# A change to a kernel

A Trainium2 kernel in raw Bass. Each change is traced through the code before it is run; then its result is given, and at the end why.

## The kernel

This version passes the check below. Parts that the changes do not touch are left out, as marked.

~~~python
from contextlib import ExitStack
import concourse.bass as bass
from concourse import mybir
F32 = mybir.dt.float32
F32R = mybir.dt.float32r
I32 = mybir.dt.int32
U32 = mybir.dt.uint32
ALU = mybir.AluOpType
ACT = mybir.ActivationFunctionType
AX_X = mybir.AxisListType.X
P = 128
def spread(ap, axis, n):
    wide = ap.unsqueeze(axis)
    shape = list(wide.shape)
    shape[axis] = n
    return wide.broadcast_to(shape)
# ... lines 17 to 32 left out
class Order:
    def __init__(self, eng, sem):
        self.eng, self.sem, self.base, self.k, self.it, self.per = eng, sem, 0, 0, 0, 0
    def mark(self, ins):
        ins.then_inc(self.sem, 1)
        self.k += 1
        return ins
    def wait(self):
        self.eng.wait_ge(self.sem, self.it * self.per + (self.base + self.k))
    def trip(self, i, per):
# ... lines 43 to 45 left out
    def leave(self, trips):
        self.base, self.k, self.it, self.per = self.base + self.per * trips, 0, 0, 0
def metaformer(nc, x, conv_w, conv_b, moe_args, delta_args, out):
    B, C, H, W = x.shape
    L = H * W
    T = B * L
    NT = T // P
    CK = C // 2
    NG = conv_w.shape[0]
    GS = 4
    E = moe_args[0][0].shape[1]
# ... lines 57 to 62 stand in the diff
    AHEAD = 2
    LISTED = SLOT_TILES + AHEAD
    with ExitStack() as top:
        def sb(name, shape, dt=F32, ctx=top):
            return ctx.enter_context(nc.sbuf_tensor(name, shape, dt))
        def ps(name, shape, dt=F32, ctx=top):
            return ctx.enter_context(nc.psum_tensor(name, shape, dt))
        def sem(name):
            return top.enter_context(nc.semaphore(name))
# ... lines 72 to 76 left out
        ident = sb("ident", [P, P])
        ones = sb("ones", [P, P])
        before = sb("before", [P, P])
        mean_w = sb("mean_w", [CK, CK])
        zeros = sb("zeros", [P, C])
# ... lines 82 to 87 stand in the diff
        bn = sb("bn", [P, GS, 6])
        aggr = sb("aggr", [P, GS, 2])
        fence = sb("fence", [P, 1])
# ... lines 91 to 93 left out
        with ExitStack() as c, nc.Block() as block:
            iota_i = sb("iota_i", [P, P], I32, c)
            @block.gpsimd
            def _(pool):
                order = Order(pool, const_pool)
                order.mark(pool.memset(ident[:], 0.0))
                order.mark(pool.memset(before[:], 1.0))
                order.mark(pool.memset(ones[:], 1.0))
# ... lines 102 to 104 left out
                    order.mark(pool.memset(t[:], e))
                order.wait()
                order.mark(pool.affine_select(out=ident[:], in_=ident[:], compare_op=ALU.not_equal, fill=1.0,
# ... lines 108 to 113 stand in the diff
                    order.mark(pool.tensor_copy(dst[:], iota_i[:, 0:n]))
                    order.wait()
        STATS_MARKS = 2 * GS + 1
# ... lines 117 to 120 left out
        def dve_order(v):
            order = Order(v, dve)
            order.base = dve_marked[0]
            return order
        def dve_leaves(order):
            dve_marked[0] = order.base + order.k
        def group_stats(v, order, i):
# ... lines 128 to 130 left out
            order.wait()
# ... lines 132 to 134 left out
            order.wait()
            order.mark(v.tensor_copy(mu_var[:, bass.ds(i * GS, GS), :], aggr[:]))
        def deviations_act(act, e, lo, hi, times=1):
            deviations[0] += 1
            act.wait_ge(stats_ready, deviations[0])
            act.activation(rstd[:, lo:hi], mu_var[:, lo:hi, 1], ACT.Sqrt, bias=eps[e][:, 0:1]).then_inc(std_ready, 1)
            deviations[1] += times
        def stats_done(v, order):
            order.wait()
            v.nop().then_inc(stats_ready, 1)
        def invert_deviations(v, lo, hi, times=1):
# ... lines 146 to 153 left out
        class Gather:
            def __init__(self, n):
                self.gathered = [sem(f"gathered{u}_{n}") for u in range(4)]
# ... lines 157 to 159 left out
            def fetch(self, pool, i):
                for u in range(4):
                    pool.wait_ge(self.idx_set, i * 4 + (u + 1))
                    pool.nop(nofuse=True)
                    for k in range(2):
                        pool.indirect_dma_start(self.got[:, u, k, :], None, slot_out,
                                                bass.IndirectOffsetOnAxis(self.at_idx[:, u, k:k + 1], 0)).then_inc(self.gathered[u], 16)
# ... lines 167 to 169 left out
            def add(self, v, order, i, last, stats, first=False):
                for u in range(4):
                    at = bass.ds(i * 4 + u, 1)
                    v.wait_ge(self.gathered[u], i * 32 + 32)
                    order.mark(v.scalar_tensor_tensor(one(res, i * 4 + u), self.got[:, u, 0, :], prob[:, at, 0], one(res, i * 4 + u),
                                                      ALU.mult, ALU.add))
                    order.wait()
                    v.scalar_tensor_tensor(one(res, i * 4 + u), self.got[:, u, 1, :], prob[:, at, 1], one(res, i * 4 + u),
                                           ALU.mult, ALU.add).then_inc(self.added, 1)
# ... lines 179 to 181 left out
                if stats:
                    if not first:
                        order.wait()
                    if last:
                        v.wait_ge(self.added, i * 4 + 4)
                    group_stats(v, order, i)
        gathers = [Gather(n) for n in range(2)]
# ... lines 189 to 194 stand in the diff
            pick = sb(nm("pick"), [P, NT, 2, E], ctx=ctx)
            rank = sb(nm("rank"), [P, NT, 2], ctx=ctx)
            listed = sb(nm("listed"), [P, 2, LISTED], U32, ctx=ctx)
            Q = 4
            RING = 4
            with ExitStack() as rc:
# ... lines 201 to 218 left out
                base = sb(nm("base"), [P, E], ctx=rc)
# ... lines 220 to 230 left out
                scattered = [sem(nm(f"scattered{u}_")) for u in range(RING)]
                TRIPS = NT // (RING * Q)
                with nc.Block() as block:
                    @block.sync
                    def _(sp):
                        sp.dma_start(gate[:], gate_w.rearrange("(k c) e -> c k e", k=2)).then_inc(gate_in, 16)
                    @block.tensor
                    def _(pe):
# ... lines 239 to 251 left out
                        def body(i, first, last):
                            for u in range(RING):
# ... lines 254 to 256 left out
                                pe.matmul(psR[:, 0:Q * E], ones[:], carry[:, 0:Q, :].rearrange("p q e -> p (q e)"),
# ... lines 258 to 263 left out
                        repeat_to_last(pe, TRIPS, body)
                        pe.wait_ge(row_ready, RING * TRIPS)
# ... lines 266 to 271 stand in the diff
                            for u in range(RING):
                                act.wait_ge(xnT_psum, i * RING + (u + 1))
                                act.activation(xnT[:], psT[:], ACT.Copy).then_inc(xnT_ready, 1)
                        repeat(act, TRIPS, body)
# ... lines 276 to 278 left out
                    def _(pool):
                        def body(i):
                            for u in range(RING):
                                pool.wait_ge(row_ready, i * RING + (u + 1))
                                pool.nop(nofuse=True)
                                for q in range(Q):
                                    for k in range(2):
                                        pool.indirect_dma_start(
                                            expert_rows, bass.IndirectOffsetOnAxis(row[:, u, q, k:k + 1], 0),
# ... lines 288 to 293 left out
                        for u in range(RING):
                            pool.wait_ge(scattered[u], TRIPS * Q * 2 * 16)
                        pool.wait_ge(padded, E * 16 * (n + 1))
                    @block.vector
                    def _(v):
# ... lines 299 to 302 left out
                        def normalise(i, u, first):
                            at_ring, trip = u % RING, i + u // RING
                            if u >= RING or not first:
                                v.wait_ge(scattered[at_ring], trip * (Q * 2 * 16))
                            for q in range(Q):
                                tile = i * (RING * Q) + (u * Q + q)
                                at = bass.ds(tile, 1)
                                v.tensor_scalar(xn[:, at_ring, q, :], one(res, tile), mu_var[:, at, 0], rstd[:, at],
                                                ALU.subtract, ALU.mult).then_inc(xn_ready, 1)
                        def body(i, first, last):
                            order.trip(i, RING * (3 * Q + 11))
                            for u in range(RING):
# ... lines 315 to 320 left out
                                order.wait()
# ... lines 322 to 324 left out
                                order.wait()
# ... lines 326 to 328 left out
                                order.wait()
                                order.mark(v.tensor_copy(idf[:], idx[:, :, 0:2]))
                                order.wait()
# ... lines 332 to 335 left out
                                order.wait()
# ... lines 337 to 340 left out
                                order.wait()
                                for q in range(Q):
                                    order.mark(v.tensor_tensor(carry[:, q + 1, :], carry[:, q, :], taken[:, q, :], ALU.add))
                                    order.wait()
# ... lines 345 to 347 left out
                                order.wait()
                                order.mark(v.tensor_tensor(mine[:], spread(place[:], 2, 2), chosen, ALU.mult))
                                order.wait()
                                order.mark(v.tensor_reduce(rank[:, group, :], mine[:], AX_X, ALU.add))
                                order.wait()
                                order.mark(v.scalar_tensor_tensor(rowf[:], idf[:], float(REGION), rank[:, group, :],
                                                                  ALU.mult, ALU.add))
                                order.wait()
# ... lines 356 to 361 left out
                        def step(ins):
                            order.mark(ins)
                            order.wait()
                        v.tensor_tensor(ex[:], logits[:], best[:].broadcast_to([P, NT, E]),
                                        ALU.subtract).then_inc(exp_in, 1)
# ... lines 367 to 383 left out
                        step(v.tensor_reduce(lf[:, 0, :], past[:], AX_X, ALU.add))
                        step(v.tensor_tensor(skipped[:], past[:], spread(tiles[:], 1, LISTED), ALU.mult))
                        step(v.tensor_reduce(lf[:, 1, :], skipped[:], AX_X, ALU.add))
                        step(v.tensor_tensor(lf[:, 1, :], tile_no[:], lf[:, 1, :], ALU.subtract))
                        step(v.tensor_scalar(lf[:, 2, :], lf[:, 0, :], float(REGION // P), None, ALU.mult))
                        step(v.tensor_tensor(lf[:, 1, :], lf[:, 1, :], lf[:, 2, :], ALU.add))
                        step(v.tensor_scalar(lf[:, 3, :], lf[:, 0, :], float(E), None, ALU.is_lt))
                        step(v.tensor_tensor(lf[:, 0, :], lf[:, 0, :], lf[:, 3, :], ALU.mult))
                        step(v.tensor_tensor(lf[:, 1, :], lf[:, 1, :], lf[:, 3, :], ALU.mult))
                        step(v.tensor_copy(listed[:], lf[:, 0:2, :]))
                        v.wait_ge(exp_done, n + 1)
                        step(v.tensor_reduce(den[:], ex[:], AX_X, ALU.add))
                        step(v.reciprocal(den[:], den[:]))
                        step(v.tensor_tensor(wide[:].rearrange("p (t k) e -> p t k e", k=2), pick[:], spread(ex[:], 2, 2), ALU.mult))
                        step(v.tensor_reduce(prob[:].rearrange("p t k -> p (t k)"), wide[:], AX_X, ALU.add))
# ... lines 399 to 412 stand in the diff
                (x_lo_ready, split, xT_psum, xT_ready, up_psum, h_ready, hT_psum, hT_ready, y_psum, y_ready, ones_set) = [
                    sem(nm(s)) for s in ("x_lo_ready", "split", "xT_psum", "xT_ready", "up_psum", "h_ready", "hT_psum", "hT_ready", "y_psum",
                                         "y_ready", "ones_set")]
                x_in = [sem(nm(f"x_in{u}_")) for u in range(2)]
                y_out = [sem(nm(f"y_out{u}_")) for u in range(2)]
                TRIPS = SLOT_TILES // 2
                LAST = SLOT_TILES - 1
# ... lines 420 to 437 stand in the diff
                            sp.wait_ge(y_ready, tile + 1)
                            sp.nop(nofuse=True)
                            sp.dma_start(out_tiles[bass.ds(tile, 1), :, :].rearrange("t p c -> (t p) c"), y[:, u, :]).then_inc(y_out[u], 16)
                        def body(i):
                            for u in range(2):
                                sp.wait_ge(xT_psum, i * 2 + (u + 1))
                                load(i * 2 + (u + 2), u)
                                if later(i) or u:
                                    store(i * 2 + (u - 1), 1 - u)
                        repeat(sp, TRIPS, body)
# ... lines 448 to 484 stand in the diff
                            pe.wait_ge(h_ready, tile + 1)
                            if not first:
                                pe.wait_ge(hT_ready, tile)
                            for k in range(FK):
                                last = pe.transpose(psH[:, k // 3, (k % 3) * P:(k % 3 + 1) * P],
                                                    h[:, u, k * P:(k + 1) * P], ident[:])
                            last.then_inc(hT_psum, 1)
                        def down(tile, u, e, first=False):
# ... lines 493 to 495 left out
                            for k in range(FK):
                                last = pe.matmul(psY[:, 0:C], hT[:, u, k, :], w2[:, k, bass.ds(e, 1), :],
                                                 start=k == 0, stop=k == FK - 1)
                            last.then_inc(y_psum, 1)
                        def body(i):
                            for u in range(2):
# ... lines 502 to 508 stand in the diff
                        repeat(pe, TRIPS, body)
                        e = expert(LAST)
                        turn_hidden(LAST, 0)
                        down(LAST, 0, e)
                    @block.scalar
# ... lines 514 to 520 stand in the diff
                        turn(0, 0)
                        turn(1, 1)
                        hidden(0, 0)
                        def body(i):
                            for u in range(2):
                                act.wait_ge(up_psum, i * 2 + (u + 1))
                                turn(i * 2 + (u + 2), u)
                                hidden(i * 2 + (u + 1), 1 - u)
# ... lines 529 to 538 stand in the diff
                        x_rest(1, 1)
                        def copy_hidden(tile, u):
                            v.wait_ge(hT_psum, tile + 1)
                            v.tensor_copy(hT[:, u, :, :].rearrange("p (a b) t -> p a (b t)", a=2),
                                          psH[:, :, 0:FH]).then_inc(hT_ready, 1)
                        def add_bias(tile, u, stored):
                            e = v.value_load(listed[0:1, 0, bass.ds(tile, 1)], min_val=0, max_val=E - 1)
# ... lines 546 to 548 left out
                            v.tensor_tensor(y[:, u, :], psY[:, 0:C], b2[:, bass.ds(e, 1), :].rearrange("p o c -> p (o c)"), ALU.add).then_inc(y_ready, 1)
# ... lines 550 to 554 left out
                                add_bias(tile, u, i if later(i) else None)
                        repeat(v, TRIPS, body)
                        copy_hidden(LAST, 0)
# ... lines 558 to 564 stand in the diff
                gather = gathers[n]
                gather.buffers(sb(nm("got"), [P, 4, 2, C], ctx=gc), sb(nm("at_idx"), [P, 4, 2], U32, ctx=gc))
                added = gather.added
                tiles_here = NT // 2 if next_eps else NT
                oc = sb(nm("oc"), [CK, 2, 2, L], ctx=gc)
                ps_o = ps(nm("ps_o"), [CK, 2, 2, L], ctx=gc)
# ... lines 571 to 573 left out
                TRIPS = tiles_here // 4
                with nc.Block() as block:
                    @block.gpsimd
                    def _(pool):
                        repeat(pool, TRIPS, lambda i: gather.fetch(pool, i))
                    @block.vector
                    def _(v):
# ... lines 581 to 590 left out
                    if next_eps:
                        @block.scalar
                        def _(act):
                            deviations_act(act, next_eps, 0, tiles_here)
                    else:
                        @block.tensor
                        def _(pe):
# ... lines 598 to 607 left out
                        def _(act):
                            def body(i):
                                for b in range(2):
# ... lines 611 to 613 left out
                                    act.activation(oc[:, b, :, :], ps_o[:, b, :, :], ACT.Copy).then_inc(o_copied, 1)
                            repeat(act, TRIPS, body)
                        @block.sync
                        def _(sp):
# ... lines 618 to 625 left out
                            for b in range(2):
                                sp.wait_ge(o_out[b], 32 * TRIPS)
        def delta(ctx):
            wq, wk, wv, wb, wo = delta_args
            NH = wb.shape[1]
            D = C // NH
# ... lines 632 to 635 left out
            HC = NH // 2
# ... lines 637 to 687 left out
            kk_out = [sem(f"kk_out{u}_") for u in range(2)]
# ... lines 689 to 695 left out
            def expand_keys(eng, hb, k, c, ready):
                n = k * NC + c
                if n >= 4:
                    eng.wait_ge(S["kk_psum"], hb * (2 * NC) + (n - 3))
                eng.tensor_tensor(k_blk[:, n % 4, :, :].rearrange("c p (h t) -> c p h t", h=HC),
                                  spread(wqT[:, k, 8 * c:8 * c + 8, 0:K], 2, HC), spread(blocks[:], 1, 8),
                                  ALU.mult).then_inc(ready, 1)
# ... lines 703 to 715 left out
            with nc.Block() as block:
                @block.gpsimd
                def _(pool):
                    order = Order(pool, S["d_pool"])
                    order.mark(pool.memset(blocks[:], 1.0))
                    order.wait()
                    order.mark(pool.affine_select(out=blocks[:], in_=blocks[:], compare_op=ALU.is_ge, fill=0.0, base=0,
                                                  pattern=[[-D, HC], [0, D]], channel_multiplier=1))
                    order.wait()
                    pool.affine_select(out=blocks[:], in_=blocks[:], compare_op=ALU.is_ge, fill=0.0, base=D - 1,
                                       pattern=[[D, HC], [0, D]], channel_multiplier=-1).then_inc(S["d_blocks"], 1)
# ... lines 727 to 729 left out
                    with pool.Fori(0, HALVES) as hb:
# ... lines 731 to 745 left out
                        for f in range(2):
                            pool.affine_select(out=kp[:, f, K:X, :, :], in_=kp[:, f, K:X, :, :], compare_op=ALU.is_ge, fill=0.0, base=0,
                                               pattern=[[1, K], [0, HC], [-1, K]], channel_multiplier=0).then_inc(S["masked"], 1)
# ... lines 749 to 762 left out
                def _(sp):
# ... lines 764 to 772 left out
                    with sp.Fori(0, HALVES) as hb:
                        def key_rows(f, b, j, part):
                            lo = (2 * b + part) * CK
# ... lines 776 to 840 left out
                def _(pe):
                    pe.wait_ge(S["d_weights"], 16 * 5)
                    with pe.Fori(0, HALVES) as hb:
# ... lines 844 to 862 left out
                        for t in range(K):
# ... lines 864 to 868 left out
                            for x in range(2):
                                for k in range(2):
                                    lo = (1 - x) * C + k * CK
# ... lines 872 to 938 left out
                def _(act):
                    with act.Fori(0, HALVES) as hb:
# ... lines 941 to 968 left out
                        for f in range(2):
# ... lines 970 to 982 left out
                            with act.Fori(0, NCH // 2) as i:
                                for u in range(2):
                                    act.wait_ge(S["wq_free"], sc * (NCH + 2) + (i * 2 + (u + 1)))
                                    act.activation(wq_n[:, u, :, :], wqT[:, f, :, :].rearrange("c (b n) x -> c b n x", n=NCH)[:, :, bass.ds(i * 2 + u, 1), :].rearrange("c b o x -> c b (o x)"),
                                                   ACT.Copy).then_inc(S["wq_ready"], 1)
                        for t in range(K):
                            act.wait_ge(S["o_turned_d"], hb * K + (t + 1))
                            act.activation(oT[:, :, t::K], bank[0:CK, 6 + t % 2, 0:2 * P].rearrange("c (k p) -> c k p", k=2), ACT.Copy).then_inc(S["o_copied_d"], 1)
                    deviations_act(act, 1e-5, 0, NT)
                @block.vector
                def _(v):
# ... lines 994 to 996 left out
                    for hb in range(HALVES):
                        def step(ins):
                            order.mark(ins)
                            order.wait()
                        v.wait_ge(S["half_open"], hb + 1)
                        for g in range(4):
# ... lines 1003 to 1006 left out
                            for q in range(4):
                                tile = hb * HT + (4 * g + q)
                                v.tensor_scalar(tn[:, u, q, :], one(res, tile), mu_var[:, bass.ds(tile, 1), 0], rstd[:, bass.ds(tile, 1)],
                                                ALU.subtract, ALU.mult).then_inc(S["t_ready"], 1)
                            v.wait_ge(S["t_ready"], hb * 16 + (4 * g + 4))
                            four = res[:, bass.ds(hb * HT + 4 * g, 4), :]
                            v.tensor_tensor(four, four, tn[:, u, :, :], ALU.add).then_inc(S["t_added"], 1)
# ... lines 1014 to 1020 left out
                        for g in range(8):
                            if hb == 0 and g % 2 == 0:
                                i = HT // 4 + g // 2
                                order.wait()
# ... lines 1025 to 1033 left out
                        for g in range(4):
                            four = heads(qkv[:, 4 * g:4 * g + 4, 0:2 * C])
                            v.tensor_tensor(four, four, spread(ss[:, 4 * g:4 * g + 4, :], 3, D), ALU.mult).then_inc(S["norms"], 1)
# ... lines 1037 to 1049 left out
                        def solve_products(f, i):
                            order.wait()
# ... lines 1052 to 1056 left out
                        def solve_subtract(f, i):
                            order.wait()
                            order.mark(v.tensor_tensor(z[:, i, f * C:(f + 1) * C], z[:, i, f * C:(f + 1) * C], red[:], ALU.subtract))
                        def solve_sums(f, i):
                            order.wait()
                            solve_reduce(i, 0, HC)
                            solve_subtract(f, i)
                        def solve_own_sums(i):
                            order.wait()
# ... lines 1066 to 1070 left out
                        def out_products(f, m):
                            order.wait()
                            for i in range(2):
                                order.mark(out_product(v, f, m, i, 0, OUT_HEADS))
                        def out_sums(f, m):
                            pair = o_sys[:, 2 * m:2 * m + 2, f * CK:(f + 1) * CK]
                            order.wait()
                            v.wait_ge(S["pool_products"], hb * POOL_PRODUCTS + (K - SHARED + K - 1 + f * (K // 2) + m + 1))
                            order.mark(v.tensor_reduce(pair, tmp[:, 0:2 * CK * (2 * m + 2)].rearrange("p (i m j) -> p i m j", i=2, m=CK), AX_X, ALU.add))
                        def out_subtract(f, m):
                            pair = o_sys[:, 2 * m:2 * m + 2, f * CK:(f + 1) * CK]
                            order.wait()
                            v.tensor_tensor(pair, pair, uo_sys[:, f, K + 2 * m:K + 2 * m + 2, :], ALU.subtract).then_inc(S["o_ready"], 1)
                        def solved(f):
                            order.wait()
                            v.nop().then_inc(S["z_ready"], 1)
                        def scan(f, beside_update, between_states, beside_products):
# ... lines 1088 to 1091 left out
                            for n in range(NCH):
# ... lines 1093 to 1096 left out
                                for s in range(2):
                                    at = slice(64 * s, 64 * s + 64)
                                    v.wait_ge(S["ws_psum"], sc * (2 * NCH) + (2 * n + s + 1))
                                    v.tensor_tensor(uo[at, u, :, :], yk[at, u, :, 0:CK],
                                                    bank[at, 4 + s, 0:C].rearrange("x (b c) -> x b c", b=2), ALU.subtract).then_inc(S["uo_ready"], 1)
                                v.nop().then_inc(S["wq_free"], 1)
                                beside_update(n)
                                for s in range(2):
                                    v.wait_ge(S["s_psum"], sc * (2 * NCH) + (2 * n + s + 1))
                                    v.tensor_tensor(s_blk[:, 2 * s:2 * s + 2, f::2, :],
                                                    bank[0:CK, 2 * s:2 * s + 2, 0:4 * CK].rearrange("c j (g m) -> c j g m", g=4)[:, :, f::2, :],
                                                    spread(spread(blocks[:].rearrange("c h d -> c (h d)"), 1, 2), 1, 2), ALU.mult).then_inc(S["s_ready"], 1)
# ... lines 1109 to 1142 left out
                        for g in range(HT // GS):
                            for q in range(GS):
# ... lines 1145 to 1147 left out
                                v.tensor_tensor(one(res, tile), one(res, tile), bank[:, 4 + j % 2, 0:C], ALU.add).then_inc(S["y_added"], 1)
                            v.wait_ge(S["y_added"], hb * HT + (g + 1) * GS)
                            order.wait()
                            group_stats(v, order, hb * (HT // GS) + g)
                        order.wait()
                        v.nop().then_inc(S["half_open"], 1)
                    deviations_dve(v, order, 0, NT)
# ... lines 1155 to 1169 stand in the diff
            with ExitStack() as a:
                xc = sb("xc", [CK, 2, T], ctx=a)
                xn = sb("xn", [CK, 2, T], ctx=a)
                BLK = 512
                NB = T // BLK
                GRP = 4
                sq = sb("sq", [CK, 2, 2, BLK], ctx=a)
# ... lines 1177 to 1184 left out
                x_in = [sem(f"images_in{g}") for g in range(NB // 2)]
                def images_there(eng, i, q):
                    if not later(i):
                        if q % 2 == 0:
                            eng.wait_ge(x_in[q // 2], 32)
                    elif q == 0:
                        for g in range(GRP // 2, NB // 2):
                            eng.wait_ge(x_in[g], 32)
                w_raw_in = [sem(f"w_raw_in{u}") for u in range(2)]
                with ExitStack() as s1:
                    ps_mean = ps("ps_mean", [CK, GRP, BLK], ctx=s1)
                    ps_var = ps("ps_var", [CK, GRP, BLK], ctx=s1)
                    with nc.Block() as block:
                        @block.sync
                        def _(sp):
                            n_img = 2 * BLK // L
                            for g in range(NB // 2):
                                b = g * n_img
                                for k in range(2):
                                    sp.dma_start(xc[:, k, b * L:(b + n_img) * L].rearrange("c (b l) -> c b l", b=n_img),
                                                 x[b:b + n_img, k * CK:(k + 1) * CK, :, :].rearrange("b c h w -> c b (h w)")).then_inc(x_in[g], 16)
# ... lines 1206 to 1208 left out
                            for g in range(NB // 2):
                                sp.wait_ge(x_in[g], 32)
                            load_experts(sp, 0, w1, w2, b2, w_in)
                        @block.scalar
                        def _(act):
                            def body(i):
                                for q in range(GRP):
# ... lines 1216 to 1218 left out
                                    act.activation(sq[:, q % 2, :, :], xn[:, :, bass.ds((i * GRP + q) * BLK, BLK)], ACT.Square).then_inc(sq_ready, 1)
# ... lines 1220 to 1225 left out
                        def _(pool):
                            def body(i):
                                for q in range(GRP):
                                    at = bass.ds((i * GRP + q) * BLK, BLK)
                                    pool.wait_ge(rs_ready, i * GRP + (q + 1))
                                    pool.tensor_tensor(xn[:, :, at], xn[:, :, at], spread(sd[:, q % 2, :], 1, 2), ALU.mult).then_inc(normed, 1)
                            repeat(pool, NB // GRP, body)
                        @block.tensor
                        def _(pe):
# ... lines 1235 to 1250 left out
                        def _(v):
                            def body(i):
                                for q in range(GRP):
# ... lines 1254 to 1256 left out
                                    v.tensor_tensor(xn[:, :, at], xc[:, :, at], spread(ps_mean[:, q, :], 1, 2), ALU.subtract).then_inc(centred, 1)
# ... lines 1258 to 1262 left out
                with ExitStack() as s2:
# ... lines 1264 to 1268 left out
                    with nc.Block() as block:
                        @block.sync
                        def _(sp):
                            def body(i):
                                for j in range(GS):
# ... lines 1274 to 1276 left out
                                    sp.dma_start(w_raw[:, u, :, :], conv_w[bass.ds(i * GS + j, 1), :, :].rearrange("o (k p) c -> p (o k) c", k=2)).then_inc(w_raw_in[u], 16)
                            repeat(sp, GS, body)
                        @block.tensor
                        def _(pe):
# ... lines 1281 to 1308 left out
                        def _(act):
                            def body(i):
                                for j in range(GS):
# ... lines 1312 to 1314 left out
                                    act.activation(w_T[:, j % 2, :, :], ps_w[:, j % 2, 0:2 * C].rearrange("c (k o) -> c k o", k=2), ACT.Copy).then_inc(wT_ready, 1)
                            repeat(act, GS, body)
                        @block.vector
                        def _(v):
                            v.wait_ge(bias_in, 32)
                            def body(i):
                                for j in range(GS):
                                    v.wait_ge(conv_psum, i * GS + (j + 1))
                                    for o in range(2):
                                        v.scalar_tensor_tensor(
                                            places(xc, o, i, j), ps_c[:, j % 2, o * B * 16:(o + 1) * B * 16].rearrange("c (r w) -> c r w", w=W // GS),
                                            bias[:, o, bass.ds(i * GS + j, 1)], places(xc, o, i, j), ALU.add, ALU.add).then_inc(conv_done, 1)
                            repeat(v, GS, body)
                with ExitStack() as s3:
                    ps_t = ps("ps_t", [P, 4, 512], ctx=s3)
                    turned, copied = sem("turned"), sem("copied")
                    with nc.Block() as block:
                        @block.tensor
                        def _(pe):
# ... lines 1334 to 1340 left out
                        def _(v):
                            order = dve_order(v)
                            def body(i):
                                order.trip(i, STATS_MARKS)
                                v.wait_ge(copied, i * GS + GS)
                                if later(i):
                                    order.wait()
# ... lines 1348 to 1353 left out
                        def _(act):
                            def body(i):
                                for u in range(GS):
                                    act.wait_ge(turned, i * GS + (u + 1))
                                    act.activation(one(res, i * GS + u), ps_t[:, u, 0:C], ACT.Copy).then_inc(copied, 1)
                            repeat(act, NT // GS, body)
                            deviations_act(act, 1e-5, 0, NT)
            moe(0, ACT.Gelu, w1, w2, b2, w_in, LOADS, m0, None, 1e-6)
# ... lines 1362 to 1368 stand in the diff
            moe(1, ACT.Relu, w1, w2, b2, w_in, LOADS, m1, lambda eng: load_experts(eng, 1, w1, w2, b2, w_in), None)
_INS = ['x', 'L0_conv_Wg', 'L0_conv_bg', 'L0_ffn_gate_w', 'L0_ffn_w_up', 'L0_ffn_b_up', 'L0_ffn_w_down', 'L0_ffn_b_down',
# ... lines 1371 to 1391 left out
~~~

## The check

Each version is built for the chip and then run in the instruction-level simulator with its race detector on. The run must end, and the outputs must be finite and agree with the reference within bounds. A version can fail by a data race, a semaphore race, a deadlock, NaN or inf, wrong values, a read of memory that it has not written, or a refusal by the build. The simulator fills memory that was never written with NaN and refuses most reads of bytes that still belong to an earlier tile.

## Change 1, to the kernel above

~~~diff
--- before.py
+++ after.py
@@ -57,6 +57,7 @@
     FF = moe_args[0][1].shape[2]
     FK = FF // P
     FH = FF // 2
+    TAIL = C - P
     SLOT_TILES = 2 * NT + E - 1
     assert SLOT_TILES % 2 == 1
     REGION = T + P
@@ -82,6 +83,7 @@
         expert_no = sb("expert_no", [P, E])
         tile_no = sb("tile_no", [P, LISTED])
         lane_no = sb("lane_no", [P, 1])
+        has_hi = sb("has_hi", [P, 1])
         eps = {e: sb(f"eps{n}", [P, 1]) for n, e in enumerate((1e-5, 1e-6))}
         mu_var = sb("mu_var", [P, NT, 2])
         rstd = sb("rstd", [P, NT])
@@ -108,6 +110,10 @@
                                               base=0, pattern=[[-1, P]], channel_multiplier=1))
                 order.mark(pool.affine_select(out=before[:], in_=before[:], compare_op=ALU.is_gt, fill=0.0,
                                               base=0, pattern=[[1, P]], channel_multiplier=-1))
+                order.mark(pool.memset(has_hi[:], 1.0))
+                order.wait()
+                order.mark(pool.affine_select(out=has_hi[:], in_=has_hi[:], compare_op=ALU.not_equal, fill=0.0,
+                                              base=-TAIL, pattern=[[0, 1]], channel_multiplier=1))
                 for dst, n, step, mult in ((expert_no, E, 1, 0), (tile_no, LISTED, 1, 0), (lane_no, 1, 0, 1)):
                     order.mark(pool.iota(iota_i[:, 0:n], pattern=[[step, n]], base=0, channel_multiplier=mult))
                     order.wait()
@@ -189,6 +195,7 @@
         def moe(n, act_fn, w1, w2, b2, w_sem, w_full, ctx, load, next_eps):
             gate_w = moe_args[n][0]
             nm = lambda s: f"{s}{n}"
+            w1 = w1 + [sb(nm("w1_tail"), [TAIL + 2, E, FF], ctx=ctx)]
             gate = sb(nm("gate"), [CK, 2, E], ctx=ctx)
             logits = sb(nm("logits"), [P, NT, E], ctx=ctx)
             best = sb(nm("best"), [P, NT, 1], ctx=ctx)
@@ -266,6 +273,7 @@
                         pe.matmul(psR[:, 0:E], ones[:], carry[:, Q, :], start=True, stop=True).then_inc(total_psum, 1)
                     @block.scalar
                     def _(act):
+                        load_tail(act, n, w1[2], w_sem)
                         if load:
                             load(act)
                         def body(i):
@@ -399,14 +407,16 @@
                         step(v.tensor_tensor(prob[:], prob[:], spread(den[:], 2, 2), ALU.mult))
                         dve_leaves(order)
             with ExitStack() as tc:
-                xt = sb(nm("xt"), [P, 2, C], ctx=tc)
-                xT_hi = sb(nm("xT_hi"), [CK + 1, 2, 2, P], F32R, ctx=tc)
-                xT_lo = sb(nm("xT_lo"), [CK, 2, 2, P], F32R, ctx=tc)
-                w1_hi = sb(nm("w1_hi"), [CK + 1, 2, E, FF], F32R, ctx=tc)
+                xt = sb(nm("xt"), [P, 2, 2 * P], ctx=tc)
+                xT_hi = sb(nm("xT_hi"), [P, 2, 2, P], F32R, ctx=tc)
+                xT_lo = sb(nm("xT_lo"), [P, 2, P], F32R, ctx=tc)
+                xT_tail = sb(nm("xT_tail"), [TAIL + 2, 2, P], F32R, ctx=tc)
+                w1_hi = sb(nm("w1_hi"), [P, E, FF], F32R, ctx=tc)
+                tail_hi = sb(nm("tail_hi"), [TAIL + 2, FF], F32R, ctx=tc)
                 h = sb(nm("h"), [P, 2, FF], ctx=tc)
                 hT = sb(nm("hT"), [P, 2, FK, P], ctx=tc)
                 y = sb(nm("y"), [P, 2, C], ctx=tc)
-                psX = ps(nm("psX"), [CK, 2, P], ctx=tc)
+                psX = ps(nm("psX"), [P, 2, P], ctx=tc)
                 psU = ps(nm("psU"), [P, 2, 512], ctx=tc)
                 psH = ps(nm("psH"), [P, 2, 512], ctx=tc)
                 psY = ps(nm("psY"), [P, 512], ctx=tc)
@@ -420,18 +430,23 @@
                 rows_of_tiles = expert_rows.rearrange("(t p) c -> t p c", p=P)
                 out_tiles = slot_out.rearrange("(t p) c -> t p c", p=P)
                 def split_weights(eng, e):
-                    for k in range(2):
-                        n_k = CK + 1 - k
-                        eng.tensor_copy(w1_hi[0:n_k, k, e, :], w1[0:n_k, k, e, :]).then_inc(split, 1)
-                        eng.wait_ge(split, 4 * e + 2 * k + 1)
-                        eng.tensor_tensor(w1[0:n_k, k, e, :].bitcast(F32R), w1[0:n_k, k, e, :],
-                                          w1_hi[0:n_k, k, e, :].bitcast(F32), ALU.subtract).then_inc(split, 1)
+                    head, both, tail = w1[0][:, e, :], w1[1][:, e, :], w1[2][:, e, :]
+                    eng.tensor_copy(w1_hi[:, e, :], head).then_inc(split, 1)
+                    eng.tensor_copy(both.bitcast(F32R), both).then_inc(split, 1)
+                    if e:
+                        eng.wait_ge(split, 5 * e)
+                    eng.tensor_scalar(tail_hi[:], tail, has_hi[0:TAIL + 2, 0:1], None, ALU.mult).then_inc(split, 1)
+                    eng.wait_ge(split, 5 * e + 3)
+                    eng.tensor_tensor(head.bitcast(F32R), head, w1_hi[:, e, :].bitcast(F32), ALU.subtract).then_inc(split, 1)
+                    eng.tensor_tensor(tail.bitcast(F32R), tail, tail_hi[:].bitcast(F32), ALU.subtract).then_inc(split, 1)
                 with nc.Block() as block:
                     @block.sync
                     def _(sp):
                         def load(tile, u):
                             r = sp.value_load(listed[0:1, 1, bass.ds(tile, 1)], min_val=0, max_val=E * REGION // P - 1)
-                            sp.dma_start(xt[:, u, :], rows_of_tiles[bass.ds(r, 1), :, :].rearrange("t p c -> (t p) c")).then_inc(x_in[u], 16)
+                            rows = rows_of_tiles[bass.ds(r, 1), :, :].rearrange("t p c -> (t p) c")
+                            sp.dma_start(xt[:, u, 0:C], rows).then_inc(x_in[u], 16)
+                            sp.dma_start(xt[:, u, C:2 * P], rows[:, P:C]).then_inc(x_in[u], 16)
                         for u in range(2):
                             load(u, u)
                         def store(tile, u):
@@ -448,37 +463,34 @@
                         store(LAST - 1, 1)
                         store(LAST, 0)
                         for u in range(2):
-                            sp.wait_ge(x_in[u], 16 * (TRIPS + 1))
+                            sp.wait_ge(x_in[u], 32 * (TRIPS + 1))
                             sp.wait_ge(y_out[u], 16 * (TRIPS + 1 - u))
                     @block.tensor
                     def _(pe):
                         pe.wait_ge(w_sem, w_full)
                         pe.wait_ge(ones_set, 1)
                         def turn_x(tile, u, trip):
-                            pe.wait_ge(x_in[u], trip * 16 + 16)
-                            for k in range(2):
-                                last = pe.transpose(psX[:, k, :], xt[:, u, k * CK:(k + 1) * CK], ident[:])
-                            last.then_inc(xT_psum, 1)
+                            pe.wait_ge(x_in[u], trip * 32 + 32)
+                            pe.transpose(psX[:, 0, :], xt[:, u, 0:P], ident[:])
+                            pe.transpose(psX[:, 1, :], xt[:, u, P:2 * P], ident[:]).then_inc(xT_psum, 1)
                         def expert(tile):
                             return pe.value_load(listed[0:1, 0, bass.ds(tile, 1)], min_val=0, max_val=E - 1)
                         def up(tile, u, e, first=False):
-                            pe.wait_ge(x_lo_ready, tile + 1)
-                            pe.wait_ge(split, e * 4 + 4)
+                            pe.wait_ge(x_lo_ready, 3 * tile + 3)
+                            pe.wait_ge(split, e * 5 + 5)
                             if not first:
                                 pe.wait_ge(h_ready, tile)
                             for f in range(2):
                                 cols = slice(f * FH, (f + 1) * FH)
-                                for k in range(2):
-                                    n_k = CK + 1 - k
-                                    pe.matmul(psU[:, f, 0:FH], xT_hi[0:n_k, u, k, :], w1_hi[0:n_k, k, bass.ds(e, 1), cols],
-                                              start=k == 0, stop=False)
-                                    pe.matmul(psU[:, f, 0:FH], xT_hi[0:n_k, u, k, :], w1[0:n_k, k, bass.ds(e, 1), cols].bitcast(F32R),
-                                              start=False, stop=False)
-                                    last = pe.matmul(psU[:, f, 0:FH], xT_lo[0:CK, u, k, :], w1_hi[0:CK, k, bass.ds(e, 1), cols],
-                                                     start=False, stop=k == 1)
+                                part = lambda w: w[:, bass.ds(e, 1), cols]
+                                pe.matmul(psU[:, f, 0:FH], xT_hi[:, u, 0, :], part(w1_hi), start=True, stop=False)
+                                pe.matmul(psU[:, f, 0:FH], xT_lo[:, u, :], part(w1_hi), start=False, stop=False)
+                                pe.matmul(psU[:, f, 0:FH], xT_hi[:, u, 0, :], part(w1[0]).bitcast(F32R), start=False, stop=False)
+                                pe.matmul(psU[:, f, 0:FH], xT_hi[:, u, 1, :], part(w1[1]).bitcast(F32R), start=False, stop=False)
+                                last = pe.matmul(psU[:, f, 0:FH], xT_tail[:, u, :], part(w1[2]).bitcast(F32R), start=False, stop=True)
                             last.then_inc(up_psum, 1)
                         turn_x(0, 0, 0)
-                        pe.wait_ge(x_lo_ready, 1)
+                        pe.wait_ge(x_lo_ready, 3)
                         turn_x(1, 1, 0)
                         up(0, 0, expert(0), first=True)
                         def turn_hidden(tile, u, first=False):
@@ -502,7 +514,7 @@
                                 tile = i * 2 + u
                                 e_next, e = expert(tile + 1), expert(tile)
                                 turn_hidden(tile, u, first=not later(i) and not u)
-                                pe.wait_ge(x_lo_ready, tile + 2)
+                                pe.wait_ge(x_lo_ready, 3 * tile + 6)
                                 turn_x(tile + 2, u, i + 1)
                                 up(tile + 1, 1 - u, e_next)
                                 down(tile, u, e, first=not later(i) and not u)
@@ -514,7 +526,9 @@
                     def _(act):
                         def turn(tile, u):
                             act.wait_ge(xT_psum, tile + 1)
-                            act.activation(xT_hi[0:CK, u, :, :], psX[:], ACT.Copy).then_inc(xT_ready, 1)
+                            act.activation(xT_hi[:, u, :, :], psX[:], ACT.Copy).then_inc(xT_ready, 1)
+                            act.wait_ge(xT_ready, tile + 1)
+                            act.activation(xT_tail[0:TAIL, u, :], xT_hi[0:TAIL, u, 1, :].bitcast(F32), ACT.Copy).then_inc(x_lo_ready, 1)
                         def hidden(tile, u):
                             act.wait_ge(up_psum, tile + 1)
                             act.activation(h[:, u, :].rearrange("p (f m) -> p f m", f=2), psU[:, :, 0:FH], act_fn).then_inc(h_ready, 1)
@@ -529,10 +543,12 @@
                         repeat(act, TRIPS, body)
                     @block.vector
                     def _(v):
-                        v.tensor_copy(xT_hi[CK:CK + 1, :, 0, :], spread(ones[CK:CK + 1, :], 1, 2)).then_inc(ones_set, 1)
+                        v.tensor_copy(xT_tail[TAIL:TAIL + 2, :, :], spread(ones[TAIL:TAIL + 2, :], 1, 2)).then_inc(ones_set, 1)
                         def x_rest(tile, u):
                             v.wait_ge(xT_ready, tile + 1)
-                            v.tensor_tensor(xT_lo[:, u, :, :], psX[:], xT_hi[0:CK, u, :, :].bitcast(F32), ALU.subtract).then_inc(x_lo_ready, 1)
+                            v.tensor_tensor(xT_lo[:, u, :], psX[:, 0, :], xT_hi[:, u, 0, :].bitcast(F32), ALU.subtract).then_inc(x_lo_ready, 1)
+                            v.tensor_tensor(xT_hi[TAIL:P, u, 1, :], psX[TAIL:P, 1, :], xT_hi[TAIL:P, u, 1, :].bitcast(F32),
+                                            ALU.subtract).then_inc(x_lo_ready, 1)
                         v.wait_ge(w_sem, w_full)
                         split_weights(v, 0)
                         x_rest(0, 0)
@@ -558,7 +574,7 @@
                         add_bias(LAST, 0, TRIPS)
                     @block.gpsimd
                     def _(pool):
-                        pool.wait_ge(split, 4)
+                        pool.wait_ge(split, 5)
                         for e in range(1, E):
                             split_weights(pool, e)
             with ExitStack() as gc:
@@ -1155,15 +1171,20 @@
                     dve_leaves(order)
         def load_experts(eng, n, w1, w2, b2, done):
             _, up, b_up, down, b_down = moe_args[n]
+            eng.dma_start(w1[0][:], up[:, 0:P, :].rearrange("e c f -> c e f")).then_inc(done, 16)
             for k in range(2):
-                eng.dma_start(w1[0:CK, k, :, :], up[:, k * CK:(k + 1) * CK, :].rearrange("e c f -> c e f")).then_inc(done, 16)
-            eng.dma_start(w1[CK:CK + 1, 0, :, :], b_up.rearrange("(o e) f -> o e f", o=1)).then_inc(done, 16)
+                eng.dma_start(w1[1][k * TAIL:(k + 1) * TAIL, :, :], up[:, P:C, :].rearrange("e c f -> c e f")).then_inc(done, 16)
             for k in range(FK):
                 eng.dma_start(w2[:, k, :, :], down[:, k * P:(k + 1) * P, :].rearrange("e p d -> p e d")).then_inc(done, 16)
             eng.dma_start(b2[:].rearrange("p e c -> p (e c)"), b_down.rearrange("e d -> (e d)").partition_broadcast(P)).then_inc(done, 16)
-        LOADS = 16 * (2 + 1 + FK + 1)
+        def load_tail(eng, n, w, done):
+            _, up, b_up, _, _ = moe_args[n]
+            eng.dma_start(w[0:TAIL, :, :], up[:, P:C, :].rearrange("e c f -> c e f")).then_inc(done, 16)
+            for r in range(2):
+                eng.dma_start(w[TAIL + r:TAIL + r + 1, :, :], b_up.rearrange("(o e) f -> o e f", o=1)).then_inc(done, 16)
+        LOADS = 16 * (3 + FK + 1 + 3)
         with ExitStack() as m0:
-            w1 = sb("w1_0", [CK + 1, 2, E, FF], ctx=m0)
+            w1 = [sb(f"w1_{s}_0", [P, E, FF], ctx=m0) for s in range(2)]
             w2 = sb("w2_0", [P, FK, E, C], ctx=m0)
             b2 = sb("b2_0", [P, E, C], ctx=m0)
             w_in = sem("w_in0")
@@ -1362,7 +1383,7 @@
         with ExitStack() as d:
             delta(d)
         with ExitStack() as m1:
-            w1 = sb("w1_1", [CK + 1, 2, E, FF], ctx=m1)
+            w1 = [sb(f"w1_{s}_1", [P, E, FF], ctx=m1) for s in range(2)]
             w2 = sb("w2_1", [P, FK, E, C], ctx=m1)
             b2 = sb("b2_1", [P, E, C], ctx=m1)
             w_in = sem("w_in1")
~~~

### Trace

1. The hunks in order.
 - `TAIL = C - P`.
 - New `has_hi` [P, 1], set by a pool memset and an `affine_select` in the constants block.
 - `w1` becomes a list; `w1_tail` [TAIL+2, E, FF] is added in `moe`.
 - `load_tail` on the ACT queue, counted on `w_sem`.
 - New shapes for `xt`, `xT_hi`, `xT_lo`, `w1_hi` and `psX`; new `xT_tail` and `tail_hi`.
 - `split_weights` makes 5 increments of `split` per expert.
 - `load` issues two DMAs on `x_in[u]`; the final waits become 32 per load.
 - `turn_x` and `up` are rewritten; `x_lo_ready` counts 3 per tile.
 - `turn` adds a second ACT copy. The ones row becomes two rows of `xT_tail`. `x_rest` has two subtracts.
 - Pool waits `split` 5. `load_experts`, `load_tail` and `LOADS` are rewritten.

2. Shapes. `xt[:, u, C:2 * P]` receives `rows[:, P:C]`, so 256 − C = C − 128 and C = 192, TAIL = 64, CK = 96. `psH` holds two groups of three blocks, which fits FK = 6, FF = 768, FH = 384. `TAIL + 2` is 66 partitions. Slices at `TAIL` start on partition 64, a quadrant boundary.

3. `has_hi`: memset 1.0, `order.wait()`, then `not_equal` on p − 64 with fill 0. Only partition 64 becomes 0, by the polarity with which `ident` gets its diagonal. The memset is waited for before the in-place select. The next iota is followed by `order.wait()`, which counts the select too. The reader is in a later Block.

4. Does the arithmetic still give x·w + b?
 - `w1[1]` has `up[P:C]` in rows 0–63 and again in 64–127, rounded in place.
 - `psX[:, 1, :]` is x[128:192] twice, because `xt` columns 128–191 and 192–255 hold the same values. ACT writes hi(x) to all 128 rows; DVE replaces rows 64–127 by x − hi(x). That matmul gives hi·hi + lo·hi.
 - The tail: `tail_hi` is hi(w) in rows 0–63, 0 in row 64 and hi(b) in row 65. After the subtract `w1[2]` holds lo(w), hi(b), lo(b). `xT_tail` holds hi(x), 1, 1. This gives hi(x)·lo(w) + b.
 - The head has hi·hi, lo·hi, hi·lo.
 Every term except lo·lo is present, once.

5. Accumulation: each `f` opens with one `start=True` into its own bank (`psU` is [P, 2, 512] fp32, 2 KiB per f) and closes with `stop=True` on the tail. All five write the same [128, 384]. Contractions match: 128 against 128 and 66 against 66. PSUM operands of DVE: one per subtract. `psX` is 1 KiB per partition, one bank.

6. F32R operands. `head`, `both` and `tail` are all rewritten through `.bitcast(F32R)` outputs before PE reads them; `w1_hi`, `xT_hi`, `xT_lo` and `xT_tail` are F32R tensors written by ACT or DVE. No matmul is left with a raw DMA-filled operand. `tensor_scalar` on pool has only SBUF operands and a [66, 1] scalar, so the no-PSUM rule is kept.

7. `split` for e = 0 on DVE: copies give 1 and 2, `tail_hi` 3, `wait_ge(split, 3)`, then 4 and 5. Pool begins at `wait_ge(split, 5)`. For e = 1: increments 6 and 7, wait 5 already met, 8, wait 8, then 9 and 10.

8. For e = 2, increments 11 and 12 are issued before `eng.wait_ge(split, 10)`. Could 11 or 12 stand in for 9 or 10, letting `tail_hi` be overwritten while expert 1's subtract reads it? All four come from pool. The Trainium skill's GPSIMD page says that a core starts instruction N+1 only after its own share of N, and that an instruction completes when all eight are done. Therefore N+1 cannot complete before N, and 10 means the tail subtract of e = 1 has finished. The first two operations of e touch neither `tail_hi` nor `tail`. At e = E − 1 the same holds. PE's `e * 5 + 5` is the last increment of e. No stand-in is possible.

9. In-place operations: `head` is read by the copy (5e+1) and overwritten after 5e+3; `tail` is read by `tail_hi` (5e+3) and overwritten after the same wait. The in-place `both` copy has identical input and output addresses, with no partial overlap.

10. `x_in`. Each load adds 2 × 16. Trip 0 waits 32, trip 1 waits 64. Could the second load's increments fill the first wait? `load(i * 2 + (u + 2), u)` follows `wait_ge(xT_psum, i * 2 + (u + 1))`, which follows PE's full wait. Each u has 1 + TRIPS loads, so the final 32·(TRIPS + 1) is exact. `xT_psum` rides on the second transpose only, and matmuls complete in program order, so both reads of `xt` are over.

11. `x_lo_ready` has two producers: ACT adds 1, DVE adds 2. Could ACT's increment for tile 1 satisfy the wait for 3 while DVE is still at tile 0? PE executes `wait_ge(x_lo_ready, 3)` before `turn_x(1, 1, 0)`, and ACT's tile 1 needs that transpose's `xT_psum`. In the loop, tile t waits 3t + 6 before `turn_x(t + 2)`. Middle example t = 5: 21 is exactly tiles 0–6, and tile 7 is transposed after it. `up(t + 1)` repeats the same threshold. The last trip ends with tile SLOT_TILES = LAST + 1, whose transpose follows 3·SLOT_TILES. `up(LAST)` asks for that value too. The increments never mix.

12. `psX` reuse: PE's next transpose follows ACT's copy and both DVE reads, through the full count. DVE reads start after `xT_ready`, so ACT and DVE do not read the bank together; the second ACT copy reads SBUF.

13. `xT_hi` slot 1: ACT's tail copy reads partitions 0–63 while DVE rewrites 64–127, with no shared bytes. The ACT copy waits for its own producer at `xT_ready` tile + 1. Reuse for tile + 2 follows `up_psum` tile + 1, after PE's last matmul of `up(tile)`; this covers `xT_tail` and, through `xT_ready`, `xT_lo`.

14. Ones rows: DVE writes `xT_tail[64:66]` once, both u; ACT writes rows 0–63 only. PE waits `ones_set`. No row of the 66 is unwritten.

15. Loads: `load_experts` issues 1 + 2 + FK + 1 DMAs and `load_tail` 3, FK + 7 together; `LOADS` is 16·(3 + FK + 1 + 3), the same. PE and DVE wait for the whole total; pool follows DVE via `split`. For n = 0 SP and ACT queues both contribute, and a full-total wait cannot be met by a subset. `w1 + [...]` rebinds locally, so the lambda for n = 1 still indexes only 0 and 1. Names `w1_0_0`, `w1_1_0`, `w1_0_1`, `w1_1_1`, `w1_tail0/1` are distinct.

16. Space: `w1` keeps 2·E·FF fp32 per partition, the tail adds E·FF and `w1_hi` loses E·FF. The net expert-stage growth is `tail_hi` 3072 bytes, `xt` 512 and `has_hi`; `xT_lo` and `xT_tail` together replace the old `xT_lo` evenly. With E taken as 8, NT 32: weights and `res` with `tail_hi` 168960, other stage buffers 19968, constants and routing about 8 KiB, near 197000 of about 212992 bytes. The value of E itself is not in the printed lines.

17. Deadlock: PE's wait for 3 needs ACT `turn(0)` and DVE `x_rest(0)`, which follows `split_weights(v, 0)` and the weight loads; none needs PE beyond `turn_x(0)`. In the loop ACT's `turn(t + 2)` needs `h_ready` t + 1, given by the previous `hidden`. The cycle does not close.

18. Weighing. No printed line yields a fault. The riskiest access is DVE's in-place rewrite of `xT_hi[TAIL:P, u, 1, :]` beside ACT's copy, closed by disjoint partitions and by `pe.wait_ge(x_lo_ready, 3 * tile + 3)`. Remaining doubt lies in the two-producer semaphore and the unseen sizes. The forecast is that the version passes.

Verdict before the run: it passes the check (chance of passing: 85 in 100).

### Result

The version passed the check. It also gave the right result on a Trainium2 chip.

## Why change 1 passed

A near version was refused by the build:

~~~text
AssertionError: ran out of SBUF while allocating tensor sq (dt.float32[96, 2, 2, 512]); need 8192B, have 1760B (base=227584, top=229344)
  line 1401, in kernel: metaformer(nc, aps['x'], aps['L0_conv_Wg'], aps['L0_conv_bg'],
  line 1190, in metaformer: sq = sb("sq", [CK, 2, 2, BLK], ctx=a)
  line 68, in sb: return ctx.enter_context(nc.sbuf_tensor(name, shape, dt))
~~~

From that version to this one (the hunks that bear on the fault; 8 others are left out):

~~~diff
--- before.py
+++ after.py
@@ -196,4 +196,5 @@
             gate_w = moe_args[n][0]
             nm = lambda s: f"{s}{n}"
+            w1 = w1 + [sb(nm("w1_tail"), [TAIL + 2, E, FF], ctx=ctx)]
             gate = sb(nm("gate"), [CK, 2, E], ctx=ctx)
             logits = sb(nm("logits"), [P, NT, E], ctx=ctx)
@@ -273,4 +274,5 @@
                     @block.scalar
                     def _(act):
+                        load_tail(act, n, w1[2], w_sem)
                         if load:
                             load(act)
@@ -1169,14 +1173,17 @@
             _, up, b_up, down, b_down = moe_args[n]
             eng.dma_start(w1[0][:], up[:, 0:P, :].rearrange("e c f -> c e f")).then_inc(done, 16)
-            for w, lo in ((w1[1], 0), (w1[1], TAIL), (w1[2], 0)):
-                eng.dma_start(w[lo:lo + TAIL, :, :], up[:, P:C, :].rearrange("e c f -> c e f")).then_inc(done, 16)
-            for r in range(2):
-                eng.dma_start(w1[2][TAIL + r:TAIL + r + 1, :, :], b_up.rearrange("(o e) f -> o e f", o=1)).then_inc(done, 16)
+            for k in range(2):
+                eng.dma_start(w1[1][k * TAIL:(k + 1) * TAIL, :, :], up[:, P:C, :].rearrange("e c f -> c e f")).then_inc(done, 16)
             for k in range(FK):
                 eng.dma_start(w2[:, k, :, :], down[:, k * P:(k + 1) * P, :].rearrange("e p d -> p e d")).then_inc(done, 16)
             eng.dma_start(b2[:].rearrange("p e c -> p (e c)"), b_down.rearrange("e d -> (e d)").partition_broadcast(P)).then_inc(done, 16)
-        LOADS = 16 * (4 + 2 + FK + 1)
+        def load_tail(eng, n, w, done):
+            _, up, b_up, _, _ = moe_args[n]
+            eng.dma_start(w[0:TAIL, :, :], up[:, P:C, :].rearrange("e c f -> c e f")).then_inc(done, 16)
+            for r in range(2):
+                eng.dma_start(w[TAIL + r:TAIL + r + 1, :, :], b_up.rearrange("(o e) f -> o e f", o=1)).then_inc(done, 16)
+        LOADS = 16 * (3 + FK + 1 + 3)
         with ExitStack() as m0:
-            w1 = [sb(f"w1_{s}_0", [r, E, FF], ctx=m0) for s, r in enumerate((P, P, TAIL + 2))]
+            w1 = [sb(f"w1_{s}_0", [P, E, FF], ctx=m0) for s in range(2)]
             w2 = sb("w2_0", [P, FK, E, C], ctx=m0)
             b2 = sb("b2_0", [P, E, C], ctx=m0)
@@ -1377,5 +1384,5 @@
             delta(d)
         with ExitStack() as m1:
-            w1 = [sb(f"w1_{s}_1", [r, E, FF], ctx=m1) for s, r in enumerate((P, P, TAIL + 2))]
+            w1 = [sb(f"w1_{s}_1", [P, E, FF], ctx=m1) for s in range(2)]
             w2 = sb("w2_1", [P, FK, E, C], ctx=m1)
             b2 = sb("b2_1", [P, E, C], ctx=m1)
~~~

Space is the place where it could most easily have broken. The near version put all three first-layer tensors in `m0` through `enumerate((P, P, TAIL + 2))`, before stage `a` allocates `xc`, `xn` and `sq`. Its message says so: `sq` needs 8192 B, base=227584, top=229344, so 1760 B remain and 6432 B are missing.

The tail tensor costs E·FF·4 bytes per partition, which is 3072·E with FF = 768, though it has only `TAIL + 2` rows.

The passing version opens `m0` with `[sb(f"w1_{s}_0", [P, E, FF], ctx=m0) for s in range(2)]`. That is 2·E·FF values per partition, exactly what the old `[CK + 1, 2, E, FF]` took. The tail is created in `moe`, by `w1 = w1 + [sb(nm("w1_tail"), ...)]`, after the `with ExitStack() as a:` has freed `xc`, `xn` and `sq`.

The loads move with it: of the `w1` list `load_experts` writes only `w1[0]` and `w1[1]` during stage `a`, and `load_tail(act, n, w1[2], w_sem)` fills the tail later. FK + 4 and 3 DMAs make the FK + 7 of `LOADS`, so `pe.wait_ge(w_sem, w_full)` covers both queues.

The deciding rule comes from the message and the code: every buffer live together must fit under the allocator's top.

The trace in hindsight. The pass rests on steps 4 to 15, which close values and ordering, and on step 15's recount, FK + 7.

The message does not refute step 16's "of about 212992 bytes". It gives top=229344 but not the address at which allocation starts, and 229344 less the 16 KiB of descriptor scratch on the SBUF page is 212960. The gap in step 16 is its scope. Step 16 added up only the expert stage and never stage `a`, where the near version failed. The values of its E and NT are not in the printed lines.

Step 6 is false in "No matmul is left with a raw DMA-filled operand": `down` reads `w2`, filled by DMA; it holds only for the F32R matmuls of `up`. It is also false in "written by ACT or DVE": for e ≥ 1 `split_weights(pool, e)` writes `w1_hi` on pool.

The pass settles step 18's doubts about the two-producer semaphore and the sizes for the simulator; the chip's result was right too.

To carry over. When a change adds a weight tensor beside preloaded ones, add up SBUF in every stage that is live with its scope, the earlier image stage included, and check that the DMAs filling it and the load total move with its allocation.
